# First full version of a two-layer NGCF graph kernel: on-chip edge binning, paired row gathers, split-float32r sums and products, and a log-softmax tail

A Trainium2 kernel in raw Bass, reviewed for correctness before it was run.

## The reference

~~~python
import numpy as np
import jax
import jax.numpy as jnp
def _softmax(x, axis=-1):
    return jax.nn.softmax(x, axis=axis)
def _gelu(x):
    return jax.nn.gelu(x, approximate=True)
def _silu(x):
    return jax.nn.silu(x)
def _sigmoid(x):
    return jax.nn.sigmoid(x)
def _layernorm(x, axis=-1, eps=1e-05):
    m = jnp.mean(x, axis=axis, keepdims=True)
    v = jnp.var(x, axis=axis, keepdims=True)
    return (x - m) / jnp.sqrt(v + eps)
def _scatter_add(tgt, idx, src, axis=0):
    return tgt.at[idx].add(src)
def _segment_sum(src, seg, n):
    return jax.ops.segment_sum(src, seg, n)
kernel_name = 'mk_rec_standalone_d1_rec_r8_ecd686'
def setup_inputs(seed: int=0):
    np.random.seed(seed)
    _w = jnp.asarray
    def _rec_inputs():
        import jax
        import jax.numpy as jnp
        _rk = jax.random.key(seed)
        r_x = jax.random.randint(jax.random.fold_in(_rk, 1), (2500,), 0, 2500, jnp.int32)
        return r_x
    r_x = _rec_inputs()
    def _L0_rec_setup():
        import jax, jax.numpy as jnp
        import numpy as np
        N_NODES = 2500
        N_EDGES = 40000
        D_EMB = 1024
        N_HID = 1024
        N_CLASS = 40
        def _spmm(row, col, val, x):
            msg = val[:, None] * x[col]
            return jax.ops.segment_sum(msg, row, num_segments=N_NODES)
        def _ngcf_layer(row, col, val, x, W1, W2):
            support = _spmm(row, col, val, x)
            return support @ W1 + support * x @ W2
        key = jax.random.key(seed)
        ks = jax.random.split(key, 10)
        x = jnp.arange(N_NODES, dtype=jnp.int64)
        edge_row = jax.random.randint(ks[0], (N_EDGES,), 0, N_NODES, dtype=jnp.int32)
        edge_col = jax.random.randint(ks[1], (N_EDGES,), 0, N_NODES, dtype=jnp.int32)
        edge_val = jax.random.uniform(ks[2], (N_EDGES,), dtype=jnp.float32)
        emb = jax.random.normal(ks[3], (N_NODES, D_EMB), dtype=jnp.float32) * 0.02
        s1 = 1.0 / np.sqrt(D_EMB)
        s2 = 1.0 / np.sqrt(N_HID)
        W1a = jax.random.normal(ks[4], (D_EMB, N_HID), dtype=jnp.float32) * s1
        W2a = jax.random.normal(ks[5], (D_EMB, N_HID), dtype=jnp.float32) * s1
        W1h = jax.random.normal(ks[6], (D_EMB, N_HID), dtype=jnp.float32) * s1
        W2h = jax.random.normal(ks[7], (D_EMB, N_HID), dtype=jnp.float32) * s1
        W1o = jax.random.normal(ks[8], (N_HID, N_CLASS), dtype=jnp.float32) * s2
        W2o = jax.random.normal(ks[9], (N_HID, N_CLASS), dtype=jnp.float32) * s2
        return {'x': x, 'edge_row': edge_row, 'edge_col': edge_col, 'edge_val': edge_val, 'emb': emb, 'W1a': W1a, 'W2a': W2a, 'W1h': W1h, 'W2h': W2h, 'W1o': W1o, 'W2o': W2o}
    _L0_rec_all = _L0_rec_setup()
    _L0_rec_in = {k: v for k, v in _L0_rec_all.items() if k in ('edge_row', 'edge_col', 'edge_val', 'emb', 'W1a', 'W2a', 'W1h', 'W2h', 'W1o', 'W2o')}
    del _L0_rec_all
    return {'r_x': r_x, 'L0_rec_edge_row': _L0_rec_in['edge_row'], 'L0_rec_edge_col': _L0_rec_in['edge_col'], 'L0_rec_edge_val': _L0_rec_in['edge_val'], 'L0_rec_emb': _L0_rec_in['emb'], 'L0_rec_W1a': _L0_rec_in['W1a'], 'L0_rec_W2a': _L0_rec_in['W2a'], 'L0_rec_W1h': _L0_rec_in['W1h'], 'L0_rec_W2h': _L0_rec_in['W2h'], 'L0_rec_W1o': _L0_rec_in['W1o'], 'L0_rec_W2o': _L0_rec_in['W2o']}
def reference(r_x, L0_rec_edge_row, L0_rec_edge_col, L0_rec_edge_val, L0_rec_emb, L0_rec_W1a, L0_rec_W2a, L0_rec_W1h, L0_rec_W2h, L0_rec_W1o, L0_rec_W2o):
    import jax
    import jax.numpy as jnp
    def _L0_rec_ref(x, edge_row, edge_col, edge_val, emb, W1a, W2a, W1h, W2h, W1o, W2o):
        import jax, jax.numpy as jnp
        import numpy as np
        N_NODES = 2500
        N_EDGES = 40000
        D_EMB = 1024
        N_HID = 1024
        N_CLASS = 40
        def _spmm(row, col, val, x):
            msg = val[:, None] * x[col]
            return jax.ops.segment_sum(msg, row, num_segments=N_NODES)
        def _ngcf_layer(row, col, val, x, W1, W2):
            support = _spmm(row, col, val, x)
            return support @ W1 + support * x @ W2
        h1 = jax.nn.relu(_ngcf_layer(edge_row, edge_col, edge_val, emb, W1a, W2a))
        h2 = jax.nn.relu(_ngcf_layer(edge_row, edge_col, edge_val, emb, W1h, W2h))
        out = _ngcf_layer(edge_row, edge_col, edge_val, h2, W1o, W2o)
        return jax.nn.log_softmax(out, axis=1)
    y = _L0_rec_ref(r_x, L0_rec_edge_row, L0_rec_edge_col, L0_rec_edge_val, L0_rec_emb, L0_rec_W1a, L0_rec_W2a, L0_rec_W1h, L0_rec_W2h, L0_rec_W1o, L0_rec_W2o)
    return y
_drawn_inputs = setup_inputs
def setup_inputs(seed=0):
    import zlib
    import numpy as np
    out = dict(_drawn_inputs(seed))
    spreads = {}
    factors = {'L0_rec_edge_val': 4.305,
     'L0_rec_emb': 3.361,
     'L0_rec_W1h': 3.345,
     'L0_rec_W2h': 8.0,
     'L0_rec_W2o': 8.0}
    for name, (base, spread) in spreads.items():
        noise = np.random.default_rng([zlib.crc32(name.encode()), seed]).standard_normal(out[name].shape)
        drawn = base * np.exp(spread * noise) if base else spread * noise
        out[name] = jnp.asarray(drawn.astype(out[name].dtype))
    for name, factor in factors.items():
        out[name] = (out[name] * factor).astype(out[name].dtype)
    return out
~~~

## The kernel

A first version; none has passed the check yet.

The kernel sorts 40,000 edges into 20 row bins of 125 nodes on chip. It ranks edges with scans and a triangular matmul, then scatters value, row and column into tile slots with one-hot matmuls. For each layer it gathers source rows in pairs of 128-edge tiles and sums them per bin with one-hot matmuls on high and low float32r halves. It multiplies the previous bin's support and support-times-input by the two weight matrices while the current bin's sums run. Layer 0 stores relu output to a DRAM buffer, layer 1 produces logits, and a log-softmax over 40 classes ends the kernel.

~~~python
from contextlib import ExitStack
import concourse.bass as bass
from concourse import mybir
DT = mybir.dt
F32, F32R, I32, BF16, F16 = DT.float32, DT.float32r, DT.int32, DT.bfloat16, DT.float16
ALU = mybir.AluOpType
ACT = mybir.ActivationFunctionType
AXIS = mybir.AxisListType
P = 128
N_NODES, N_EDGES, D, N_CLASS = 2500, 40000, 1024, 40
M = 125
BINS = N_NODES // M
EP = 125
EJ = N_EDGES // EP
TILE = 128
PAIR = 2 * TILE
PAIRS = (N_EDGES + BINS * (PAIR - 1)) // PAIR
PAIRS += PAIRS % 2
TILES = 2 * PAIRS
RING = 4
KC = D // P
HALF = 512
N_FIELDS = 5
COL_MID = N_NODES // 2
STARTS, EXTRAS = 0, 32
MAX_PAIR = PAIRS - 1
def ngcf_kernel(nc, edge_row, edge_col, edge_val, emb, w1h, w2h, w1o, w2o, out):
    h2 = nc.dram_tensor("h2", (N_NODES, D), F32, kind="Internal").ap()
    sources = [emb, h2]
    source_blocks = [t.rearrange("(b p) d -> b p d", p=M) for t in sources]
    h2_blocks = source_blocks[1]
    with ExitStack() as ctx:
        def sb(name, shape, dt):
            return ctx.enter_context(nc.sbuf_tensor(name, shape, dt))
        def sem(name):
            return ctx.enter_context(nc.semaphore(name))
        w_hi = sb("w_hi", [P, 2 * KC, D], F32R)
        w_lo = sb("w_lo", [P, 2 * KC, D], F32R)
        raw = sb("raw", [P, RING, D], F32)
        msg_hi = sb("msg_hi", [P, RING, D], F32R)
        msg_lo = sb("msg_lo", [P, RING, D], F32R)
        row_hot = sb("row_hot", [P, 2, P], F32R)
        conv_hi = sb("conv_hi", [P, 2, 2, P], F32R)
        conv_lo = sb("conv_lo", [P, 2, 2, P], F32R)
        slots = sb("slots", [P, 3, TILES], F32)
        slot_val, slot_row, slot_col = slots[:, 0, :], slots[:, 1, :], slots[:, 2, :].bitcast(I32)
        hots_16 = slots[:, :, :].rearrange("p f t -> p (f t)").bitcast(F16)
        hot_hi = hots_16[:, 0:2 * TILES].rearrange("p (s t) -> p s t", s=2)
        hot_lo = hots_16[:, 2 * TILES:2 * TILES + 2 * N_FIELDS * P].rearrange(
            "p (s f l) -> p s f l", s=2, f=N_FIELDS)
        gather_idx = sb("gather_idx", [P, RING], I32)
        iota_row = sb("iota_row", [P, P], F32)
        iota_lo = sb("iota_lo", [P, P], F16)
        iota_hi = sb("iota_hi", [P, TILES], F16)
        ident = sb("ident", [P, P], F32)
        lower = sb("lower", [P, P], F32)
        ones = sb("ones", [P, P], F32)
        table = sb("table", [P, 64], I32)
        bin_stat = sb("bin_stat", [P, 8, BINS], F32)
        bin_int = sb("bin_int", [P, BINS], I32)
        stat = sb("stat", [P, 2, BINS], F32)
        region = sb("region", [P, 4608], F32)
        def edge_array(n):
            return region[0:EP, n * EJ:(n + 1) * EJ]
        e_row_i, e_col_i = edge_array(0).bitcast(I32), edge_array(1).bitcast(I32)
        e_pos_i, e_tmp_i = e_row_i, e_col_i
        e_val, e_rowf, e_bin = edge_array(2), edge_array(3), edge_array(4)
        e_rank = e_rowf
        fields = [edge_array(7), edge_array(8), edge_array(9), edge_array(5), edge_array(6)]
        v_hi, v_mid, v_lo, e_rloc, e_colc = fields
        e_ind, e_scan, e_tmp = edge_array(10), edge_array(11), edge_array(12)
        e_hi, e_lo = e_ind, e_scan
        e_half = region[0:EP, 12 * EJ:12 * EJ + EJ // 2].bitcast(BF16)
        support = region[0:M, 0:D]
        block = region[0:M, D:2 * D]
        h_out = region[0:M, 2 * D:3 * D]
        conv_f32 = region[:, 2 * D:2 * D + 512].rearrange("p (r s m) -> p r s m", r=2, s=2)
        w_out = region[:, 3 * D:3 * D + 2 * KC * N_CLASS].rearrange("p (w c k) -> p w c k", w=2, c=KC)
        LOG0 = 3 * D + 2 * KC * N_CLASS
        logits = region[0:M, LOG0:LOG0 + BINS * N_CLASS].rearrange("p (b k) -> p b k", b=BINS)
        exps = region[0:M, 0:BINS * N_CLASS].rearrange("p (b k) -> p b k", b=BINS)
        ps = ctx.enter_context(nc.psum_tensor("ps", [P, 8, HALF], F32))
        BASE_BANK, FIELD_BANK = 0, 1
        SUM_BANK, OUT_BANK, T_BANK = (0, 2), 4, 6
        edges_in, consts_ready, counts_ready, base_ready = (
            sem("edges_in"), sem("consts_ready"), sem("counts_ready"), sem("base_ready"))
        hot_ready, hot_used, slots_ready, table_ready = (
            sem("hot_ready"), sem("hot_used"), sem("slots_ready"), sem("table_ready"))
        w_in = [sem(f"w_in{s}") for s in range(RING)]
        w_hi_ready, w_lo_ready, w_out_in = sem("w_hi_ready"), sem("w_lo_ready"), sem("w_out_in")
        dve_step = sem("dve_step")
        LAYERS = (0, 1)
        def both(name):
            return [sem(f"{name}{layer}") for layer in LAYERS]
        row_in = [[sem(f"row_in{layer}_{s}") for s in range(RING)] for layer in LAYERS]
        idx_copied, pairs_asked, gathered = both("idx_copied"), both("pairs_asked"), both("gathered")
        msg_hi_ready, msg_lo_ready, row_hot_ready = both("msg_hi_ready"), both("msg_lo_ready"), both("row_hot_ready")
        slot_free = both("slot_free")
        block_in, support_ready, product_ready = both("block_in"), both("support_ready"), both("product_ready")
        turned, conv_hi_ready, conv_lo_ready = both("turned"), both("conv_hi_ready"), both("conv_lo_ready")
        chunk_done, out_ready = both("chunk_done"), both("out_ready")
        h2_stored = sem("h2_stored")
        soft_step, exp_ready, ln_ready, result_ready, stored = (
            sem("soft_step"), sem("exp_ready"), sem("ln_ready"), sem("result_ready"), sem("stored"))
        def bin_bounds(eng, b):
            first = eng.value_load(table[0:1, bass.ds(STARTS + b, 1)], min_val=0, max_val=MAX_PAIR)
            extra = eng.value_load(table[0:1, bass.ds(EXTRAS + b, 1)], min_val=0, max_val=MAX_PAIR)
            return first, extra
        def total_pairs(eng):
            return eng.value_load(table[0:1, STARTS + BINS:STARTS + BINS + 1], min_val=2, max_val=PAIRS)
        def portion(eng, first, extra, c, pair):
            lo = eng.snap(first + 1 + ((extra * c) >> 3))
            hi = eng.snap(first + 1 + ((extra * (c + 1)) >> 3))
            with eng.If(lo < hi):
                with eng.Fori(lo, hi) as i:
                    pair(i.with_bounds(min_val=1, max_val=MAX_PAIR))
        block_ctx = ctx.enter_context(nc.Block())
        @block_ctx.sync
        def _(sp):
            sp.dma_start(e_row_i, edge_row.rearrange("(p j) -> p j", p=EP)).then_inc(edges_in, 16)
            sp.dma_start(e_col_i, edge_col.rearrange("(p j) -> p j", p=EP)).then_inc(edges_in, 16)
            sp.dma_start(e_val, edge_val.rearrange("(p j) -> p j", p=EP)).then_inc(edges_in, 16)
            for q in range(2 * KC):
                if q >= RING:
                    sp.wait_ge(w_lo_ready, q - RING + 1)
                w = (w1h, w2h)[q // KC]
                c = q % KC
                sp.dma_start(raw[:, q % RING, :], w[c * P:(c + 1) * P, :]).then_inc(w_in[q % RING], 16)
            sp.wait_ge(slots_ready, 1)
            sp.dma_start(w_out[:, 0], w1o.rearrange("(c p) k -> p c k", p=P)).then_inc(w_out_in, 16)
            sp.dma_start(w_out[:, 1], w2o.rearrange("(c p) k -> p c k", p=P)).then_inc(w_out_in, 16)
            total = total_pairs(sp)
            for layer in LAYERS:
                with sp.Fori(0, total, 2) as i:
                    for s in range(RING):
                        sp.wait_ge(row_in[layer][s], i * 8 + 16)
                        sp.sem_inc(gathered[layer], 1)
            sp.wait_ge(result_ready, 1)
            sp.dma_start(out.rearrange("(b p) k -> p b k", p=M), logits).then_inc(stored, 16)
            sp.wait_ge(stored, 16)
        @block_ctx.gpsimd
        def _(pool):
            nc.gpsimd.iota(iota_row[:], pattern=[[1, P]], base=0, channel_multiplier=0,
                           allow_small_or_imprecise_dtypes=True).then_inc(consts_ready, 1)
            nc.gpsimd.iota(iota_lo[:], pattern=[[1, P]], base=0, channel_multiplier=0,
                           allow_small_or_imprecise_dtypes=True).then_inc(consts_ready, 1)
            nc.gpsimd.iota(iota_hi[:], pattern=[[1, TILES]], base=0, channel_multiplier=0,
                           allow_small_or_imprecise_dtypes=True).then_inc(consts_ready, 1)
            nc.gpsimd.memset(ones[:], 1.0).then_inc(consts_ready, 1)
            pool.wait_ge(consts_ready, 4)
            nc.gpsimd.affine_select(out=lower[:], in_=ones[:], compare_op=ALU.is_gt, fill=0.0, base=0,
                                    pattern=[[1, P]], channel_multiplier=-1).then_inc(consts_ready, 1)
            nc.gpsimd.affine_select(out=ident[:], in_=ones[:], compare_op=ALU.is_equal, fill=0.0, base=0,
                                    pattern=[[1, P]], channel_multiplier=-1).then_inc(consts_ready, 1)
            for q in range(2 * KC):
                pool.wait_ge(w_hi_ready, q + 1)
                nc.gpsimd.tensor_tensor(w_lo[:, q, :], raw[:, q % RING, :], w_hi[:, q, :].bitcast(F32),
                                        ALU.subtract).then_inc(w_lo_ready, 1)
            pool.wait_ge(slots_ready, 1)
            total = total_pairs(pool)
            for layer in LAYERS:
                if layer == 1:
                    pool.wait_ge(h2_stored, 16 * BINS)
                source = sources[layer]
                def gather_pair(i, h, free):
                    if free:
                        pool.wait_ge(msg_lo_ready[layer], i * 2 - 2)
                    nc.gpsimd.tensor_copy(gather_idx[:, 2 * h:2 * h + 2],
                                          slot_col[:, bass.ds(i * 2, 2)]).then_inc(idx_copied[layer], 1)
                    pool.wait_ge(idx_copied[layer], i + 1)
                    pool.sem_inc(pairs_asked[layer], 1)
                    for s in (2 * h, 2 * h + 1):
                        nc.gpsimd.indirect_dma_start(
                            out=raw[:, s, :], out_offset=None, in_=source,
                            in_offset=bass.IndirectOffsetOnAxis(ap=gather_idx[:, s:s + 1], axis=0),
                        ).then_inc(row_in[layer][s], 16)
                for h in range(2):
                    gather_pair(h, h, False)
                with pool.Fori(2, total, 2) as i:
                    i = i.with_bounds(min_val=2, max_val=PAIRS - 2)
                    for h in range(2):
                        gather_pair(i + h, h, True)
        @block_ctx.scalar
        def _(act):
            nc.scalar.preload_act_table_set("natural_log_exp_and_others")
            for q in range(2 * KC):
                act.wait_ge(w_in[q % RING], 16 * (q // RING + 1))
                nc.scalar.activation(w_hi[:, q, :], raw[:, q % RING, :], ACT.Copy).then_inc(w_hi_ready, 1)
            act.wait_ge(slots_ready, 1)
            for layer in LAYERS:
                def load_block(w):
                    act.dma_start(block, source_blocks[layer][bass.ds(w, 1)].rearrange("o p d -> (o p) d")
                                  ).then_inc(block_in[layer], 16)
                def pair(i):
                    slot = act.snap((i & 1) * 2)
                    for s in range(2):
                        act.wait_ge(gathered[layer], i * 2 + s + 1)
                        act.wait_ge(slot_free[layer], i * 2 + s + 1)
                        nc.scalar.activation(msg_hi[:, bass.ds(slot + s, 1), :].rearrange("p o d -> p (o d)"),
                                             raw[:, bass.ds(slot + s, 1), :].rearrange("p o d -> p (o d)"),
                                             ACT.Copy, scale=slot_val[:, bass.ds(i * 2 + s, 1)],
                                             ).then_inc(msg_hi_ready[layer], 1)
                def convert(w, c):
                    q = w * KC + c
                    act.wait_ge(turned[layer], q + 1)
                    if not isinstance(q, int) or q >= 2:
                        act.wait_ge(chunk_done[layer], q - 1)
                    turned_c = ps[:, T_BANK + c % 2, 0:2 * P].rearrange("p (s m) -> p s m", s=2)[:, :, 0:M]
                    to = (conv_hi, conv_f32)[layer][:, c % 2, :, 0:M]
                    nc.scalar.activation(to, turned_c, ACT.Copy).then_inc(conv_hi_ready[layer], 1)
                def finish(w):
                    act.wait_ge(chunk_done[layer], w * KC + KC)
                    if layer == 0:
                        if not isinstance(w, int) or w >= 1:
                            act.wait_ge(h2_stored, w * 16)
                        nc.scalar.activation(h_out, ps[0:M, OUT_BANK:OUT_BANK + 2, :].rearrange("p n d -> p (n d)"),
                                             ACT.Relu).then_inc(out_ready[layer], 1)
                    else:
                        nc.scalar.activation(logits[:, bass.ds(w, 1), :].rearrange("p o k -> p (o k)"),
                                             ps[0:M, OUT_BANK, 0:N_CLASS], ACT.Copy).then_inc(out_ready[layer], 1)
                def store(w):
                    if layer == 0:
                        act.wait_ge(out_ready[layer], w + 1)
                        act.dma_start(h2_blocks[bass.ds(w, 1)].rearrange("o p d -> (o p) d"), h_out
                                      ).then_inc(h2_stored, 16)
                def step(b, parity, sums=True, multiplies=True):
                    w = b - 1
                    later = not isinstance(b, int) or b >= 2
                    if sums:
                        first, extra = bin_bounds(act, b)
                        pair(first)
                    if multiplies:
                        end = first if sums else total_pairs(act)
                        act.wait_ge(slot_free[layer], end * 2 + RING)
                        if later:
                            act.wait_ge(turned[layer], w * KC)
                        nc.scalar.activation(
                            support, ps[0:M, SUM_BANK[1 - parity]:SUM_BANK[1 - parity] + 2, :].rearrange("p n d -> p (n d)"),
                            ACT.Copy).then_inc(support_ready[layer], 1)
                        convert(w, 0)
                        if later:
                            finish(w - 1)
                    for c in range(KC):
                        if sums:
                            portion(act, first, extra, c, pair)
                        if multiplies and c < KC - 1:
                            convert(w, c + 1)
                        if multiplies and c == 0 and later:
                            store(w - 1)
                    if multiplies and sums:
                        load_block(b)
                if layer == 1:
                    act.wait_ge(h2_stored, 16 * BINS)
                load_block(0)
                step(0, 0, multiplies=False)
                step(1, 1)
                with act.Fori(2, BINS, 2) as b:
                    b = b.with_bounds(min_val=2, max_val=BINS - 2)
                    step(b, 0)
                    step(b + 1, 1)
                step(BINS, 0, sums=False)
                finish(BINS - 1)
                store(BINS - 1)
            act.wait_ge(soft_step, 2)
            nc.scalar.activation(exps, logits, ACT.Exp).then_inc(exp_ready, 1)
            act.wait_ge(soft_step, 3)
            nc.scalar.activation(stat[0:M, 1, :], stat[0:M, 0, :], ACT.Ln).then_inc(ln_ready, 1)
        @block_ctx.vector
        def _(dve):
            steps = [0]
            def then(ins):
                steps[0] += 1
                ins.then_inc(dve_step, 1)
                dve.wait_ge(dve_step, steps[0])
            for layer in LAYERS:
                dve.sem_inc(slot_free[layer], RING)
            dve.wait_ge(edges_in, 48)
            rest = e_val
            for part in (v_hi, v_mid, v_lo):
                then(nc.vector.tensor_copy(e_half, rest))
                then(nc.vector.tensor_copy(part, e_half))
                if part is not v_lo:
                    then(nc.vector.tensor_tensor(e_val, rest, part, ALU.subtract))
            nc.vector.tensor_scalar(e_colc, e_col_i, -float(COL_MID), None, ALU.add)
            then(nc.vector.tensor_copy(e_rowf, e_row_i))
            then(nc.vector.tensor_scalar(e_bin, e_rowf, float(M), None, ALU.is_ge))
            for b in range(2, BINS):
                then(nc.vector.scalar_tensor_tensor(out=e_bin, in0=e_rowf, scalar=float(M * b), in1=e_bin,
                                                    op0=ALU.is_ge, op1=ALU.add))
            then(nc.vector.scalar_tensor_tensor(out=e_rloc, in0=e_bin, scalar=-float(M), in1=e_rowf,
                                                op0=ALU.mult, op1=ALU.add))
            then(nc.vector.memset(e_rank, 0.0))
            count = bin_stat[0:EP, 0, :]
            dve.wait_ge(consts_ready, 6)
            ones_row = ones[0:EP, 0:1].broadcast_to([EP, EJ])
            for b in range(BINS):
                then(nc.vector.tensor_scalar(e_ind, e_bin, float(b), None, ALU.is_equal))
                then(nc.vector.tensor_tensor_scan(e_scan, ones_row, e_ind, 0.0, ALU.mult, ALU.add))
                nc.vector.tensor_copy(count[:, b:b + 1], e_scan[:, EJ - 1:EJ])
                then(nc.vector.tensor_tensor(e_tmp, e_ind, e_scan, ALU.mult))
                then(nc.vector.tensor_tensor(e_rank, e_rank, e_tmp, ALU.add))
            nc.vector.tensor_copy(bin_stat[:, 7, 0:1], ones[:, 0:1]).then_inc(counts_ready, 1)
            dve.wait_ge(base_ready, 1)
            base = ps[0:EP, BASE_BANK, 0:BINS]
            totals = ps[:, BASE_BANK, 64:64 + BINS]
            pairs, incl, first, last = (bin_stat[:, k, :] for k in range(1, 5))
            off = bin_stat[0:EP, 5, :]
            then(nc.vector.tensor_scalar(bin_int[:], totals, float(PAIR - 1), None, ALU.add))
            then(nc.vector.tensor_scalar(bin_int[:], bin_int[:], 8, None, ALU.logical_shift_right))
            then(nc.vector.tensor_scalar(pairs, bin_int[:], 1.0, None, ALU.max))
            then(nc.vector.tensor_tensor_scan(incl, ones[:, 0:1].broadcast_to([P, BINS]), pairs, 0.0, ALU.mult, ALU.add))
            then(nc.vector.tensor_tensor(first, incl, pairs, ALU.subtract))
            then(nc.vector.tensor_scalar(bin_int[:, 0:1], incl[:, BINS - 1:BINS], 1.0, None, ALU.add))
            then(nc.vector.tensor_scalar(bin_int[:, 0:1], bin_int[:, 0:1], 1, 1, ALU.logical_shift_right, ALU.logical_shift_left))
            then(nc.vector.tensor_copy(incl[:, BINS - 1:BINS], bin_int[:, 0:1]))
            then(nc.vector.tensor_tensor(last, incl, first, ALU.subtract))
            nc.vector.tensor_copy(table[:, STARTS:STARTS + BINS], first)
            nc.vector.tensor_copy(table[:, STARTS + BINS:STARTS + BINS + 1], incl[:, BINS - 1:BINS])
            then(nc.vector.tensor_scalar(table[:, EXTRAS:EXTRAS + BINS], last, -1.0, None, ALU.add))
            then(nc.vector.scalar_tensor_tensor(out=off, in0=first[0:EP], scalar=float(PAIR), in1=base,
                                                op0=ALU.mult, op1=ALU.add))
            then(nc.vector.tensor_scalar(off, off, -1.0, None, ALU.add))
            for b in range(BINS):
                then(nc.vector.tensor_scalar(e_tmp, e_bin, float(b), off[:, b:b + 1], ALU.is_equal, ALU.mult))
                then(nc.vector.tensor_tensor(e_rank, e_rank, e_tmp, ALU.add))
            then(nc.vector.tensor_copy(e_pos_i, e_rank))
            then(nc.vector.tensor_scalar(e_tmp_i, e_pos_i, 7, None, ALU.logical_shift_right))
            then(nc.vector.tensor_copy(e_hi, e_tmp_i))
            then(nc.vector.tensor_scalar(e_tmp_i, e_pos_i, TILE - 1, None, ALU.bitwise_and))
            then(nc.vector.tensor_copy(e_lo, e_tmp_i))
            def hots(j, s, free):
                if free:
                    dve.wait_ge(hot_used, j - 1)
                nc.vector.tensor_scalar(hot_hi[0:EP, s, :], iota_hi[0:EP, :], e_hi[:, bass.ds(j, 1)], None, ALU.is_equal)
                for f in range(N_FIELDS):
                    to = hot_lo[0:EP, s, f, :]
                    last = nc.vector.tensor_scalar(to.bitcast(BF16) if f < 3 else to, iota_lo[0:EP, :],
                                                   e_lo[:, bass.ds(j, 1)], fields[f][:, bass.ds(j, 1)],
                                                   ALU.is_equal, ALU.mult)
                last.then_inc(hot_ready, 1)
            for j in range(4):
                hots(j, j % 2, j >= 2)
            with dve.Fori(4, EJ, 4) as j:
                j = j.with_bounds(min_val=4, max_val=EJ - 4)
                for u in range(4):
                    hots(j + u, u % 2, True)
            dve.wait_ge(hot_used, EJ)
            slot_field = [ps[:, FIELD_BANK + f, 0:TILES] for f in range(N_FIELDS)]
            then(nc.vector.tensor_copy(slot_val, slot_field[0]))
            then(nc.vector.tensor_tensor(slot_val, slot_val, slot_field[1], ALU.add))
            then(nc.vector.tensor_tensor(slot_val, slot_val, slot_field[2], ALU.add))
            then(nc.vector.tensor_copy(slot_row, slot_field[3]))
            nc.vector.tensor_scalar(slot_col, slot_field[4], float(COL_MID), None, ALU.add).then_inc(slots_ready, 1)
            for layer in LAYERS:
                def pair(i):
                    slot = dve.snap((i & 1) * 2)
                    for s in range(2):
                        dve.wait_ge(msg_hi_ready[layer], i * 2 + s + 1)
                        nc.vector.scalar_tensor_tensor(
                            out=msg_lo[:, bass.ds(slot + s, 1), :].rearrange("p o d -> p (o d)"),
                            in0=raw[:, bass.ds(slot + s, 1), :].rearrange("p o d -> p (o d)"),
                            scalar=slot_val[:, bass.ds(i * 2 + s, 1)],
                            in1=msg_hi[:, bass.ds(slot + s, 1), :].rearrange("p o d -> p (o d)").bitcast(F32),
                            op0=ALU.mult, op1=ALU.subtract).then_inc(msg_lo_ready[layer], 1)
                    for s in range(2):
                        dve.wait_ge(slot_free[layer], i * 2 + s + 3)
                        nc.vector.tensor_scalar(row_hot[:, s, :], iota_row[:], slot_row[:, bass.ds(i * 2 + s, 1)],
                                                None, ALU.is_equal).then_inc(row_hot_ready[layer], 1)
                def convert(w, c):
                    if layer == 0:
                        dve.wait_ge(conv_hi_ready[layer], w * KC + c + 1)
                        turned_c = ps[:, T_BANK + c % 2, 0:2 * P].rearrange("p (s m) -> p s m", s=2)[:, :, 0:M]
                        nc.vector.tensor_tensor(conv_lo[:, c % 2, :, 0:M], turned_c,
                                                conv_hi[:, c % 2, :, 0:M].bitcast(F32),
                                                ALU.subtract).then_inc(conv_lo_ready[layer], 1)
                def step(b, parity, sums=True, multiplies=True):
                    w = b - 1
                    if sums:
                        first, extra = bin_bounds(dve, b)
                        pair(first)
                    if multiplies:
                        dve.wait_ge(support_ready[layer], b)
                        dve.wait_ge(block_in[layer], b * 16)
                        nc.vector.tensor_tensor(block, support, block, ALU.mult).then_inc(product_ready[layer], 1)
                        convert(w, 0)
                    for c in range(KC):
                        if sums:
                            portion(dve, first, extra, c, pair)
                        if multiplies and c < KC - 1:
                            convert(w, c + 1)
                if layer == 0:
                    dve.wait_ge(dve_step, steps[0])
                    dve.wait_ge(slots_ready, 1)
                step(0, 0, multiplies=False)
                step(1, 1)
                with dve.Fori(2, BINS, 2) as b:
                    b = b.with_bounds(min_val=2, max_val=BINS - 2)
                    step(b, 0)
                    step(b + 1, 1)
                step(BINS, 0, sums=False)
            dve.wait_ge(out_ready[1], BINS)
            maxima = stat[0:M, 0, :]
            nc.vector.tensor_reduce(maxima, logits, AXIS.X, ALU.max).then_inc(soft_step, 1)
            dve.wait_ge(soft_step, 1)
            nc.vector.tensor_tensor(logits, logits, maxima.unsqueeze(2).broadcast_to([M, BINS, N_CLASS]),
                                    ALU.subtract).then_inc(soft_step, 1)
            dve.wait_ge(exp_ready, 1)
            nc.vector.tensor_reduce(maxima, exps, AXIS.X, ALU.add).then_inc(soft_step, 1)
            dve.wait_ge(ln_ready, 1)
            nc.vector.tensor_tensor(logits, logits, stat[0:M, 1, :].unsqueeze(2).broadcast_to([M, BINS, N_CLASS]),
                                    ALU.subtract).then_inc(result_ready, 1)
        @block_ctx.tensor
        def _(pe):
            pe.wait_ge(consts_ready, 6)
            pe.wait_ge(counts_ready, 1)
            nc.tensor.matmul(ps[0:EP, BASE_BANK, 0:BINS], lower[0:EP, 0:EP], bin_stat[0:EP, 0, :], start=True, stop=True)
            nc.tensor.matmul(ps[:, BASE_BANK, 64:64 + BINS], ones[0:EP, :], bin_stat[0:EP, 0, :],
                             start=True, stop=True).then_inc(base_ready, 1)
            def scatter(j, s, start):
                pe.wait_ge(hot_ready, j + 1)
                for f in range(N_FIELDS):
                    hot = hot_lo[0:EP, s, f, :]
                    last = nc.tensor.matmul(ps[:, FIELD_BANK + f, 0:TILES], hot.bitcast(BF16) if f < 3 else hot,
                                            hot_hi[0:EP, s, :], start=start, stop=True, skip_group_check=True)
                last.then_inc(hot_used, 1)
            for j in range(4):
                scatter(j, j % 2, j == 0)
            with pe.Fori(4, EJ, 4) as j:
                for u in range(4):
                    scatter(j + u, u % 2, False)
            pe.wait_ge(slots_ready, 1)
            for layer in LAYERS:
                def pair(i, parity, start):
                    slot = pe.snap((i & 1) * 2)
                    for s in range(2):
                        pe.wait_ge(msg_lo_ready[layer], i * 2 + s + 1)
                        pe.wait_ge(row_hot_ready[layer], i * 2 + s + 1)
                        for part in (msg_hi, msg_lo):
                            for n in range(2):
                                last = nc.tensor.matmul(
                                    ps[:, SUM_BANK[parity] + n, :], row_hot[:, s, :],
                                    part[:, bass.ds(slot + s, 1), n * HALF:(n + 1) * HALF].rearrange("p o d -> p (o d)"),
                                    start=start and s == 0 and part is msg_hi, stop=True, skip_group_check=True)
                        last.then_inc(slot_free[layer], 1)
                def turn(w, c):
                    q = w * KC + c
                    if not isinstance(q, int) or q >= 2:
                        pe.wait_ge((conv_lo_ready, conv_hi_ready)[layer][layer], q - 1)
                    for k, rows in enumerate((support, block)):
                        last = nc.tensor.transpose(ps[:, T_BANK + c % 2, k * P:k * P + M],
                                                   rows[:, c * P:(c + 1) * P], ident[0:M, 0:M])
                    last.then_inc(turned[layer], 1)
                def chunk(w, c):
                    q = w * KC + c
                    pe.wait_ge((conv_lo_ready, conv_hi_ready)[layer][layer], q + 1)
                    if c == 0 and (not isinstance(w, int) or w >= 1):
                        pe.wait_ge(out_ready[layer], w)
                    for k in range(2):
                        if layer == 0:
                            hi, lo = conv_hi[:, c % 2, k, 0:M], conv_lo[:, c % 2, k, 0:M]
                            for x, y in ((hi, w_hi), (hi, w_lo), (lo, w_hi)):
                                for n in range(2):
                                    last = nc.tensor.matmul(
                                        ps[0:M, OUT_BANK + n, :], x, y[:, k * KC + c, n * HALF:(n + 1) * HALF],
                                        start=c == 0 and k == 0 and x is hi and y is w_hi, stop=True, skip_group_check=True)
                        else:
                            last = nc.tensor.matmul(ps[0:M, OUT_BANK, 0:N_CLASS], conv_f32[:, c % 2, k, 0:M],
                                                    w_out[:, k, c, :], start=c == 0 and k == 0, stop=True,
                                                    skip_group_check=True)
                    last.then_inc(chunk_done[layer], 1)
                def step(b, parity, sums=True, multiplies=True):
                    w = b - 1
                    if sums:
                        first, extra = bin_bounds(pe, b)
                        if not isinstance(b, int) or b >= 2:
                            pe.wait_ge(support_ready[layer], b - 1)
                        pair(first, parity, True)
                    if multiplies:
                        pe.wait_ge(support_ready[layer], b)
                        pe.wait_ge(product_ready[layer], b)
                        turn(w, 0)
                    for c in range(KC):
                        if sums:
                            portion(pe, first, extra, c, lambda i: pair(i, parity, False))
                        if multiplies:
                            if c < KC - 1:
                                turn(w, c + 1)
                            chunk(w, c)
                if layer == 0:
                    pe.wait_ge(w_lo_ready, 2 * KC)
                else:
                    pe.wait_ge(w_out_in, 32)
                step(0, 0, multiplies=False)
                step(1, 1)
                with pe.Fori(2, BINS, 2) as b:
                    b = b.with_bounds(min_val=2, max_val=BINS - 2)
                    step(b, 0)
                    step(b + 1, 1)
                step(BINS, 0, sums=False)
_INS = ["L0_rec_edge_row", "L0_rec_edge_col", "L0_rec_edge_val", "L0_rec_emb",
        "L0_rec_W1h", "L0_rec_W2h", "L0_rec_W1o", "L0_rec_W2o"]
def kernel(**inputs):
    import numpy as np
    import concourse.bacc as bacc
    from concourse.bass_utils import run_bass_kernel_spmd
    nc = bacc.Bacc("TRN2", target_bir_lowering=False, num_devices=1)
    arrays, args = {}, []
    for name in _INS:
        a = np.ascontiguousarray(inputs[name])
        arrays[f"in_{name}"] = a
        args.append(nc.dram_tensor(f"in_{name}", a.shape, mybir.dt.from_np(a.dtype), kind="ExternalInput").ap())
    out = nc.dram_tensor("out", (N_NODES, N_CLASS), F32, kind="ExternalOutput").ap()
    ngcf_kernel(nc, *args, out)
    return run_bass_kernel_spmd(nc, [arrays], core_ids=[0]).results[0]["out"]
~~~

## The check

The check is the build for the chip, then a run in the instruction-level simulator with its race detector on. The run must end, and the outputs must be finite and agree with the reference within bounds. The ways it can end:

A. it passes
B. a data race: two accesses to the same memory (SBUF, PSUM or DRAM) that nothing orders, a PSUM bank conflict among them
C. a semaphore race: a wait that different increments can meet, or an increment or clear that is not ordered with a wait and can change what the wait sees
D. deadlock or hang: instructions wait on each other for ever, whether the build finds the cycle, the simulator stops, or the run times out
E. NaN or inf turns up in an output or on the way
F. wrong values: finite, but they differ from the reference by more than the check allows
G. a read of memory that was never written or still holds another tile's data, or an access out of bounds
H. the build refuses the kernel: no space, an operand or instruction that the hardware rules do not allow, or a check of the builder such as low-precision accumulation
I. the chip stops the program with an error

## The review, before the run

**Space.** SBUF per partition comes to 212,160 bytes: 131,072 for `w_hi`/`w_lo`, 49,152 for `raw` and the messages, 18,432 for `region`, and the rest small. The Trainium skill's SBUF page leaves about 208 KiB (212,992) usable, so it fits with about 800 bytes spare. PSUM uses all eight banks. `logits` ends at column 4512 of 4608.

**Binning.** `PAIRS` is 45100//256 = 176, so `TILES` is 352. A position is `first*256 + base + rank - 1`, with an inclusive rank and an exclusive prefix from `lower` (i > p), so positions are unique. `hots_16` needs 1984 of 2112 halves. Columns centred at 1250 are exact in fp16, and three bf16 parts hold a float32 value. Empty slots give value 0, row 0, column 1250, which is harmless. Each field has its own bank, started only at j = 0. `hot_used >= j-1` frees the parity slot.

**The two count matmuls in bank 0.** Both set start. The skill's PSUM page says start clears bits, not data, and neither range accumulates afterwards. The paired transposes in one T bank are safe for the same reason.

**Gather ring.** Pool waits for `msg_lo_ready >= 2i-2`, so pair i-2 has been read by both ACT and DVE. Each `row_in` semaphore has one DMA in flight, and `i*8+16` equals 16 per visit. SP relays into `gathered` in tile order. `pairs_asked` and `table_ready` are never waited on, and nothing needs them. The first gathers reuse `raw` after the weight split. Pool's wait on its own `idx_copied` follows its last `w_lo` read in order.

**Message slots.** `slot_free` starts at 4. ACT's `t+1` means tile t-4 is consumed, and DVE's `t+3` for `row_hot` means t-2 is consumed. DVE's initial increment precedes every PE increment through `msg_lo_ready`, so the two sources cannot be confused.

**Sum banks.** PE waits `support_ready >= b-1` before restarting a parity. ACT waits `slot_free >= end*2+RING` before reading. The parities are banks 0–1 and 2–3.

**Transpose and conversion.** `turn` waits for q-2 to be converted, and in layer 0 that is `conv_lo_ready`, which implies the ACT read too. `convert` waits `chunk_done >= q-1`. `chunk(w,0)` waits `out_ready >= w`.

**Block buffer.** `load_block(b)` follows `convert(w,7)`, which waited for all eight turns, so the product has been read. DVE waits `b*16`, matching b loads.

**Cycles.** ACT, DVE and PE all run first pair, support/product/first turn, portion c, conversion c+1. No engine waits for a later step of another. SP and Pool cover `total` pairs, equal to the sum of `extra + 1`, with the pad pair placed in the last bin.

**Layer change.** Pool and ACT wait `h2_stored >= 320`. This orders the DRAM reads, the `h_out`/`conv_f32` overlay and the `raw` reuse. PE and DVE inherit it through `msg_hi_ready[1]`. `w_out` is loaded after `slots_ready`, when arrays 9 to 11 are dead.

**Tail.** `soft_step` 1, 2, 3 matches the three DVE steps. `exps` overlays `support` only after the last turn. Max is subtracted before Exp, so the sum is at least 1. The output view maps row `b*125+p` correctly.

**Numerics.** hi·hi + hi·lo + lo·hi keeps nearly float32 accuracy. Layer 1 products are plain float32.

**Least trust.** Build rules deserve the least trust:
- `hot.bitcast(BF16)` as stationary against fp16 `hot_hi`.
- The float32r stationary operand of odd width 125.
- Bounds inferred for `snap((i & 1) * 2)`.
- Instructions with four register-held addresses.

None of these contradicts a rule in view. The skill's PSUM page reports matmuls with fewer than 128 columns running normally.

Chances: A 0.64, B 0.07, C 0.03, D 0.04, E 0.01, F 0.05, G 0.02, H 0.13, I 0.01.

Forecast: A

## The result

The version passed the check.

## Why

The pass shows that no access, wait or value the check covers went wrong. The reasons below come from reading the code. Each slip named is a counterfactual, not run.

**Space and overlays.** The SBUF tensors add up to 212,160 bytes per partition, and the build accepted them. The fit depends on sharing bytes. `hot_hi` and `hot_lo` lie inside `slots`, and DVE writes `slot_val` only after `dve.wait_ge(hot_used, EJ)`. By then PE has made 320 increments, one per column, so no one-hot is still being read. Waiting for a smaller count could let `slot_val` overwrite `hot_hi`, the moving operand, while it is in use.

**Positions.** `PAIRS` is 45100 // 256 = 176, which is even. The 20 bins can need at most 176 pairs, so rounding the total to even also stays within 176. The gather loop steps by 2 and needs that even total. Columns reach 2499, which fp16 cannot hold exactly throughout. Subtracting 1250 (`COL_MID`) keeps them within ±1250, where every integer is exact. Without the centring, some gather indices could round to a neighbouring row.

**Gather ring.** `pool.wait_ge(msg_lo_ready[layer], i * 2 - 2)` holds pair i until pair i-2 has been read by ACT and then DVE. It also protects `gather_idx`, because those messages exist only once the gathers have landed. Each raw slot has its own `row_in` semaphore with one DMA in flight, so `i * 8 + 16` means 16, 32, 48 on successive trips. One semaphore shared by slots in flight could reach a count from a mixture of DMAs. SP relays arrivals into `gathered` in tile order, so ACT can wait on a plain tile number although its slot is chosen at run time.

**Message slots.** For tile t, ACT waits for `slot_free` at t+1. Four of that count come from DVE's initial increment, so PE has finished tile t-4, the last user of that slot. DVE waits for t+3 before writing `row_hot`, so tile t-2 is finished and its two slots are safe. A target one lower would allow a write under a matmul that is still reading.

**Sum banks.** Bins alternate between banks 0–1 and 2–3. ACT reads bin b-1 after `act.wait_ge(slot_free[layer], end * 2 + RING)`. From bin 2 of each layer on, PE restarts a parity only after `pe.wait_ge(support_ready[layer], b - 1)`. Only the first high-half matmul in each bank of a bin has start set, so the low half and later pairs accumulate.

**Transposes and products.** `turn` waits until chunk q-2 is converted. In layer 0 it waits on `conv_lo_ready`, which covers both the ACT and the DVE read. `convert` waits for `chunk_done` at q-1, so the buffer it overwrites has been consumed. `load_block(b)` comes after `convert(w, 7)`, which needs all eight turns, so PE has finished with `block`.

**Progress.** ACT, DVE and PE read `first` and `extra` from one table and split each bin by the same shifts. All three take the first pair, then the support or product with the first turn, then portion c before conversion c+1. The waits among these three engines in those steps are met by work that comes earlier in this shared order.

**Layer change.** `h2_stored` at 16 × 20 = 320 precedes the layer 1 gathers on Pool and the block loads on ACT.

**Not settled.** The margin to the check's bounds is not shown. No run leaves out the split halves, so their need is unproven. Other seeds, with other bin sizes, are not run.

## On a chip

A skill page gives the on-chip Exp an error of up to 165 ULP in the range measured. Nothing shown settles the chip's float32r rounding or the run time, and no run on a chip is shown.

## The review in hindsight

The forecast was right. Working the waits as tile distances decided it: "ACT's `t+1` means tile t-4 is consumed, and DVE's `t+3` for `row_hot` means t-2 is consumed". With the `row_in` arithmetic and the sum-bank waits, this closed the most likely races with numbers. Putting the largest share of the remaining chance, 0.13 of 0.36, on the build rules was reasonable. The build accepted the mixed bf16 and fp16 operands, the width of 125 and the register-held addresses.

Two checks are missing from the text. The review counts the halves in `hots_16` but never says that they share bytes with `slot_val`, `slot_row` and `slot_col`, nor quotes `dve.wait_ge(hot_used, EJ)`, which makes that safe. It also does not compare the kernel's structure with the reference. The kernel leaves out the layer with `W1a` and `W2a`, which is correct because `h1` is never used and `h2` is computed from `emb`. Both points hold, so the letter was not affected.

The paragraph on cycles gives the shared order in one sentence and quotes no wait. It is right, but thinner than the others.

## What to carry to other kernels

In a kernel with hand-written semaphores, turn each wait into a distance: which earlier tile must be finished, and whether that tile was the last user of the slot. Include any initial increments in the count. Give each DMA in flight its own completion semaphore, or wait for the full total of those that share it, as `edges_in` does with 48, since two that share one can reach a single DMA's target before either has fully landed. Where tensors share bytes, list every overlay and find the wait that ends the old use.
